# A change to a kernel

A Trainium2 kernel in Tile. Each change is traced through the code before it is run; then its result is given, and at the end why.

## The inputs

From the reference program:

~~~python
kernel_name = 'mk_conv_seq_d2_conv_nchw128_68a323'
~~~

The reference program's inputs, by name, type and shape:

~~~text
x: float32 [4, 128, 128, 128]
L0_conv_ln1_g: float32 [128]
L0_conv_ln1_b: float32 [128]
L0_conv_w_qkv: float32 [128, 384]
L0_conv_w_out: float32 [128, 128]
L0_conv_b_out: float32 [128]
L0_conv_ln2_g: float32 [128]
L0_conv_ln2_b: float32 [128]
L0_conv_w_p0: float32 [128, 256]
L0_conv_b_p0: float32 [256]
L0_conv_dw_k: float32 [256, 1, 5, 5]
L0_conv_bn_g: float32 [256]
L0_conv_bn_b: float32 [256]
L0_conv_w_p2: float32 [256, 128]
L0_conv_b_p2: float32 [128]
L1_conv_w1: float32 [128, 128, 3, 3]
L1_conv_w2: float32 [128, 128, 3, 3]
L1_conv_gamma1: float32 [128]
L1_conv_beta1: float32 [128]
L1_conv_gamma2: float32 [128]
L1_conv_beta2: float32 [128]
~~~

## The kernel

This version passes the check below. Parts that the changes do not touch are left out, as marked.

~~~python
from contextlib import ExitStack, nullcontext
import concourse.bass as bass
import concourse.tile as tile
from concourse import bass_isa, mybir
from concourse.masks import make_identity
from concourse._compat import with_exitstack
F32 = mybir.dt.float32
F8 = mybir.dt.float8e4
AF = mybir.ActivationFunctionType
ALU = mybir.AluOpType
AX = mybir.AxisListType
P = 128
HEADS = 4
HD = P // HEADS
RS = 16
STEP = RS - 2
NR = (P - RS) // STEP + 1
NT = RS * RS
RB = 4
LB = 8
NBLK = P // RB
NU2 = NBLK // 2
QW = P + 2
LN_EPS = 1e-5
BN_EPS = 1e-5
ROUND = 12582912.0
N_TAPS = 25
MAX_SCORE = 64.0
GR = 8
# ... lines 30 to 39 stand in the diff
@with_exitstack
def layers(
    ctx: ExitStack,
    tc: tile.TileContext,
    safe: bool,
    flag: bass.AP,
    x: bass.AP,
    ln1_g: bass.AP,
    ln1_b: bass.AP,
    w_qkv: bass.AP,
    w_out: bass.AP,
    b_out: bass.AP,
    ln2_g: bass.AP,
    ln2_b: bass.AP,
    w_p0: bass.AP,
    b_p0: bass.AP,
    dw_k: bass.AP,
    bn_g: bass.AP,
    bn_b: bass.AP,
    w_p2: bass.AP,
    b_p2: bass.AP,
    w1: bass.AP,
    w2: bass.AP,
    gamma1: bass.AP,
    beta1: bass.AP,
    gamma2: bass.AP,
    beta2: bass.AP,
    out: bass.AP,
):
    nc = tc.nc
    B = x.shape[0]
    PSUM = bass.MemoryType.PSUM
    tag = "s" if safe else "f"
    const = ctx.enter_context(tc.tile_pool(name=f"const_{tag}", bufs=1))
    dram = ctx.enter_context(
# ... lines 75 to 85 stand in the diff
    def vector(v, name):
        n = v.shape[0] // P
        t = vectors[:, used[0] : used[0] + n]
        used[0] += n
        nc.sync.dma_start(out=t, in_=v.rearrange("(h p) -> p h", p=P))
        return t
    nc.scalar.preload_act_table_set("natural_log_exp_and_others")
# ... lines 93 to 102 left out
    g1, b1 = vector(ln1_g, "g1"), vector(ln1_b, "b1")
# ... lines 104 to 106 left out
    g2, b2 = vector(ln2_g, "g2"), vector(ln2_b, "b2")
    wp0 = const.tile([P, 2, P], F32, name="wp0")
    nc.sync.dma_start(out=wp0, in_=w_p0.rearrange("p (h m) -> p h m", h=2))
    bp0 = vector(b_p0, "bp0")
    with (
        tc.tile_pool(name=f"prep_{tag}", bufs=1) as prep,
        tc.tile_pool(name=f"ps_p_{tag}", bufs=1, space=PSUM) as ps_p,
    ):
        center = prep.tile([P, P], F32, name="center")
        nc.vector.tensor_scalar(center, ident, -1.0 / P, None, ALU.add)
# ... lines 117 to 119 left out
        nc.tensor.matmul(pb[:, 0:1], wqkv[:, :P], b1, start=True, stop=True)
        nc.vector.tensor_copy(qb, pb[:, 0:1])
        bv = prep.tile([P, 1], F32, name="bv")
        nc.tensor.matmul(pb[:, 1:2], wqkv[:, 2 * P :], b1, start=True, stop=True)
        nc.vector.tensor_copy(bv, pb[:, 1:2])
        nc.tensor.matmul(pb[:, 2:3], wo, bv, start=True, stop=True)
        nc.vector.tensor_tensor(bo, pb[:, 2:3], bo, ALU.add)
        for h in range(2):
            nc.tensor.matmul(pb[:, 3 + h : 4 + h], wp0[:, h, :], b2, start=True, stop=True)
        nc.vector.tensor_tensor(bp0, pb[:, 3:5], bp0, ALU.add)
        nc.vector.tensor_scalar(wqkv, wqkv, g1, None, ALU.mult)
        nc.vector.tensor_scalar(wp0, wp0, g2, None, ALU.mult)
        for w in (wqkv, wp0.rearrange("p h m -> p (h m)")):
            n = w.shape[1]
            pw = ps_p.tile([P, 3 * P], F32, name="pw")
            nc.tensor.matmul(pw[:, :n], center, w, start=True, stop=True)
            nc.vector.tensor_copy(w, pw[:, :n])
    quad = const.tile([P, HEADS], F32, name="quad")
    nc.vector.tensor_reduce(quad, ident.rearrange("p (q d) -> p q d", d=32), AX.X, ALU.add)
    bands = [(b, i) for b in range(B) for i in range(NR)]
    units = [(b, 0, NG) for b in range(B - 1)] + [(B - 1, g, n) for g, n in ((0, 8), (8, 4), (12, 4))]
    sctx = ctx.enter_context(ExitStack())
# ... lines 142 to 151 stand in the diff
        )
        rp, op = pool("rp", 2), pool("op", 2)
        y2p = pool("y2p", 1)
        work, dev, xnp, xfp = pool("work", 1), pool("dev", 2), pool("xnp", 3), pool("xfp", 2)
        rowp = pool("rowp", 4, space=bass.MemoryType.DRAM)
        small = pool("small", 6)
        ps_s, ps_o, ps_m = (pool(n, k, space=PSUM) for n, k in (("ps_s", 1), ("ps_o", 1), ("ps_m", 3)))
# ... lines 159 to 247 stand in the diff
            ks = const.tile([P, 1], F32, name=f"kscale{n}")
            wq.append(q)
            kscale.append(ks)
            held = {}
            def load():
                held["w"] = scratch(9 * P)
                nc.sync.dma_start(out=held["w"], in_=w)
            def largest():
# ... lines 256 to 258 left out
                store(row[0:1, :P].rearrange("a p -> p a"), am)
            def spread():
                row = held["row"]
                held["am"] = dev.tile([P, 256], F32, name="rstd")[:, :P]
                nc.sync.dma_start(out=held["am"], in_=bass.AP(row.tensor, row.offset, [[0, P], [1, P]]))
            def scales():
                alpha = held["alpha"] = small.tile([P, 1], F32, name="alpha", bufs=2)
                nc.vector.tensor_reduce(alpha, held["am"], AX.X, ALU.max)
                nc.vector.tensor_scalar(alpha, alpha, 1e-12, None, ALU.add)
# ... lines 268 to 274 left out
            def to_int():
                nc.vector.tensor_scalar(held["w"], held["w"], ROUND, None, ALU.add)
# ... lines 277 to 283 left out
            return [load, largest, spread, clip_all, widen, to_int, to_f8]
# ... lines 285 to 291 left out
        def normalise(src, n, sel=None):
# ... lines 293 to 298 left out
                ps = ps_m.tile([P, 2, 256], F32, name="pm")
# ... lines 300 to 337 left out
            def scaled():
                xn = held.pop("xn")
                halves = [xn[:, hh * n // 2 : (hh + 1) * n // 2] for hh in range(2)]
                for hh, t in enumerate(halves):
                    by = held["all"][hh].rearrange("p q w -> p (q w)") if sel is not None else t
# ... lines 343 to 345 left out
        def store(out, in_):
            stores.append((out, in_))
        def flush(n, engine=nc.sync):
            for out, in_ in stores[:n]:
                engine.dma_start(out=out, in_=in_)
            del stores[:n]
# ... lines 352 to 385 left out
        def ln1_chunks(t, sel=None):
            chunks = []
            for at, (r, n) in enumerate(row_blocks(t)):
# ... lines 389 to 400 left out
                def project(m, hh, r=r, n=n // 2, held=held):
                    r = r + hh * n
                    pm = ps_m.tile([P, 512], F32, name="pm")
# ... lines 404 to 415 left out
        def post_begin(t):
            b, i = bands[t]
            rows = RS if i == NR - 1 else STEP
# ... lines 419 to 428 left out
        def post_chunks(t, sel=None):
            b, i = bands[t]
            chunks = []
            for at, (r, n) in enumerate(finished(t)):
# ... lines 433 to 436 left out
                def project(hh, r=r, n=n, at=at, held=held):
                    if hh == 0:
                        held["xf"] = xfp.tile([P, LB * P], F32, name="xf")
                    px = slice(hh * n // 2 * P, (hh + 1) * n // 2 * P)
                    pm = ps_m.tile([P, 512], F32, name="pm")
                    po = pm[:, : n // 2 * P]
                    product(po, wo, rows_of(ob[t], r + hh * n // 2, n // 2))
                    nc.vector.scalar_tensor_tensor(
                        held["xf"][:, px], po, bo, xr[t, at][:, px], ALU.add, ALU.add
                    )
                    if hh:
                        row = i * STEP + r
                        cut = min(n, GR - row % GR)
                        for a, z in ((0, cut), (cut, n)):
                            if z > a:
                                g, ro = divmod(row + a, GR)
                                store(
                                    xf_d[b].rearrange("p (h o g c) -> p h o g c", h=2, o=GR, c=P)[
                                        :, g // 8, ro : ro + z - a, g % 8, :
                                    ],
                                    held["xf"][:, a * P : z * P].rearrange("p (r c) -> p r c", c=P),
                                )
                def second(held=held, scaled=scaled):
                    held["xn"] = scaled()
                def p0(h, hh, r=r, n=n // 2, held=held):
                    row = i * STEP + r + hh * n
                    pm = ps_m.tile([P, 512], F32, name="pm")
# ... lines 464 to 586 stand in the diff
            def late(k):
                if k < early:
                    load(k, 2, 2, 0)
                    load(k, 1, 3, 1)
# ... lines 591 to 629 stand in the diff
            S = {}
            def begin():
                ob[t] = op.tile([P, RS, P], F32, name="ob")
            def queries(j, hs, r=0, n=RS):
                return qs[t][hs, r : r + n, j * STEP : j * STEP + RS]
            def region(src, j):
                return src[t][:, j].rearrange("p r c -> p (r c)")
            def values_in(j):
                two = range(j, min(j + 2, NR))
                pv = ps_m.tile([P, 2, 2, P], F32, name="pm")
                for m in range(len(two)):
# ... lines 641 to 645 left out
                nc.scalar.copy(v[:, : len(two)], pv[:, : len(two)])
                for m in range(len(two)):
                    S["v", j + m] = v[:, m]
            def scores(j):
                sc = [ps_s.tile([P, 2, 2, NT], F32, name=f"sc{p}") for p in range(2)]
                for kc in range(2):
                    for h in range(HEADS):
                        hs = slice(h * HD, (h + 1) * HD)
                        nc.tensor.matmul(
                            sc[h // 2][:, h % 2, kc, :].rearrange("p (r c) -> p r c", c=RS),
                            region(kr, j)[hs, kc * P : (kc + 1) * P], queries(j, hs),
# ... lines 657 to 659 left out
                for p in range(2):
                    pt = att.tile([P, 2, 2, NT], F32, name="pt")
                    nc.scalar.activation(pt, sc[p], AF.Exp)
                    S["pt", j].append(pt)
            def halves(j):
                S["sm", j] = []
                for p in range(2):
                    sm = sums.tile([P, 2, NT], F32, name=f"sm{p}")
                    pt = S["pt", j][p]
                    add = nc.vector.tensor_tensor if p else nc.gpsimd.tensor_tensor
                    add(sm, pt[:, :, 0, :], pt[:, :, 1, :], ALU.add)
                    S["sm", j].append(sm)
            def scores_safe(j):
# ... lines 673 to 677 left out
                for h in range(HEADS):
                    hs = slice(h * HD, (h + 1) * HD)
                    sc = ps_s.tile([P, 2, 2, NT], F32, name=f"sc{h % 2}")
# ... lines 681 to 706 left out
            def values(j):
                pt, v = S.pop(("pt", j)), S.pop(("v", j))
                po = ps_o.tile([P, 2, NT], F32, name="po")
                for kc in range(2):
                    for h in range(HEADS):
                        hs = slice(h * HD, (h + 1) * HD)
# ... lines 713 to 716 left out
                if not safe:
                    sm = S.pop(("sm", j))
                    for h in range(HEADS):
                        hs = slice(h * HD, (h + 1) * HD)
# ... lines 721 to 730 left out
                else:
                    rd = sums.tile([P, NT], F32, name="rd")
                    nc.vector.reciprocal(rd, po[:, 1, :])
# ... lines 734 to 737 left out
                if j:
                    seam = o[:, :, j * STEP : j * STEP + 2]
                    nc.gpsimd.tensor_tensor(seam, seam, part, ALU.add)
# ... lines 741 to 744 left out
        def beside(t, sel=None):
            one = list(early) if t else ln1_chunks(1)
            early[:] = ln1_chunks(t + 2) if t + 2 < T else []
            two = post_chunks(t - 1, sel) if t else []
            had = len(todo)
            if t >= 2:
                b, i = bands[t - 2]
                if i == NR - 1 and b < B - 1:
                    todo.extend(conv_steps(b))
                    share[0] = NR if b < B - 2 else 5
                elif b == B - 1 and i == 4:
                    todo.extend(conv_steps(B - 1))
                    share[0] = 2
                elif b == B - 1 and i == 6:
                    todo.extend(conv_steps(B))
                    share[0] = 1
            fresh = len(todo) > had
            n = len(todo) // share[0] if fresh else -(-len(todo) // max(share[0], 1))
            conv = [todo.pop(0) for _ in range(n)]
            share[0] -= 1
            a1, a2 = one if one else ([None] * 9,) * 2
            b1, b2 = two if two else ([None] * 11,) * 2
            if t == T:
                return [
                    *conv, *left, *b1[:2], *b2[:2], b1[2], b1[3], b2[2], b2[3], b1[4], b2[4], b1[5], b2[5],
                    b1[6], *b1[7:], b2[6], *b2[7:],
                ]
# ... lines 772 to 778 stand in the diff
            x2 = lambda: fetch(t, 1)
# ... lines 780 to 801 stand in the diff
                if s:
                    n = len(stores)
# ... lines 804 to 810 stand in the diff
            todo += one[n : n + 1] + two[max(n - 1, 0) : n]
        todo += band_matrices()
        share[0] = NR + 1
        for blk in row_blocks(0):
            xb[0, blk[0]] = load_rows(xp, "xt", 0, *blk)
        bng, bnb = vector(bn_g, "bng"), vector(bn_b, "bnb")
# ... lines 817 to 821 left out
        with nullcontext() if safe else tc.manual_schedule(engines=MANUAL):
            ln1_begin(0)
            sel = selector(scratch(4 * P))
            for steps in zip(*ln1_chunks(0, sel)):
                run(steps)
            last = None
            for t in range(T):
                flush(len(stores))
                scores, halves, values_in, values = attention(t)
                if t + 1 < T:
# ... lines 832 to 837 stand in the diff
                    halves(j)
                    if j == 0 and t:
                        post_begin(t - 1)
                    run(side[1])
                    if j % 2 == 0:
                        values_in(j)
# ... lines 844 to 847 left out
            assert not todo
            flush(len(stores))
            post_begin(T - 1)
            bctx.close()
            pools = [actx.enter_context(tc.tile_pool(name=f"late{n}_{tag}", bufs=n)) for n in (1, 2)]
            run(left)
            left.clear()
            flush(len(stores))
            rest = conv_rest(len(units) - 1, pools[0], pools[0], pools[1])
            run(beside(T, selector(pools[0].tile([P, 4 * P], F32, name="sel"))))
            flush(len(stores))
            rest()
    def affine(mean, var, n, gamma, beta, name):
        rs = const.tile([P, n], F32, name=f"rs{name}")
        nc.vector.tensor_scalar(rs, var, BN_EPS, None, ALU.add)
# ... lines 863 to 869 left out
    def batchnorm(st, gamma, beta, ks, times, name):
# ... lines 871 to 874 left out
        at = B * NBLK - 8
# ... lines 876 to 880 left out
        def most():
            nc.vector.bn_aggr(mv, st[:, :at, :].rearrange("p c s -> p (c s)"))
            half = at * RB * P / 2.0
# ... lines 884 to 902 left out
    with (
        nullcontext() if safe else tc.manual_schedule(engines=MANUAL),
        tc.tile_pool(name=f"bn0_{tag}", bufs=1) as bn0,
        tc.tile_pool(name=f"ps_q_{tag}", bufs=1, space=PSUM) as ps_q,
    ):
        nk = NCK * 2 * 4
# ... lines 909 to 936 left out
    if not safe:
        with (
            tc.tile_pool(name="prep2", bufs=1) as prep,
            tc.tile_pool(name="ps_p2", bufs=1, space=PSUM) as ps_p,
# ... lines 941 to 969 left out
    st1 = const.tile([P, B * NBLK, 6], F32, name="st1")
    st2 = const.tile([P, B * NBLK, 6], F32, name="st2")
# ... lines 972 to 979 left out
    U = 2 * RB * P
    units = [(b, h * GR + (k - 1) % GR) for b in range(B) for h in range(2) for k in range(GR)]
    conv_units = [(b, k) for b in range(B) for k in range(2 * GR)]
# ... lines 983 to 989 left out
    def conv3x3(pool, n, w):
        b, k = conv_units[n]
        pc = pool.tile([P, 2, RB, P], F32, name="pc")
        for h in range(2):
            for t in range(9):
                dy, dx = divmod(t, 3)
                r = first_row(k % GR + dy - 1) + k // GR * 8 + h * RB
                nc.tensor.matmul(
                    pc[:, h], w[:, t, :], q1[b][:, r : r + RB, dx : dx + P],
                    start=(t == 0), stop=(t == 8),
                )
        return pc.rearrange("p h r c -> p h (r c)")
    def stats_of(st, n, pc):
        for h in range(2):
            nc.vector.bn_stats(st[:, 2 * n + h, :], pc[:, h])
# ... lines 1005 to 1012 left out
    def gelu_stage():
        with (
            tc.tile_pool(name="ld", bufs=3) as ld,
            tc.tile_pool(name="bw", bufs=2) as bw,
            tc.tile_pool(name="ps_b", bufs=2, space=PSUM) as ps_b,
            tc.tile_pool(name="ps_c", bufs=2, space=PSUM) as ps_c,
        ):
            loaded, stores = {}, []
            def load(n):
                b, k = units[n]
                cv = ld.tile([P, 2, U], F32, name="cv")
                nc.sync.dma_start(
                    out=cv,
                    in_=cv_d[b][k // GR].rearrange("(h p) m g x -> p h (m g x)", p=P)[:, :, pixels(k % GR)],
                )
                loaded[n] = [cv]
# ... lines 1029 to 1033 left out
            def gelus(n):
                for px in (slice(0, U // 2), slice(U // 2, U)) if n == 0 else (slice(0, U),):
                    cv = loaded[n][0][:, :, px]
                    for h in range(2):
                        nc.scalar.activation(
                            cv[:, h], cv[:, h], AF.Gelu, bias=sh0[:, h : h + 1], scale=sc0[:, h : h + 1]
                        )
                    nc.scalar.activation(cv, cv, AF.Gelu)
            def second_projection(n):
                b, k = units[n]
                cv, xf = loaded.pop(n)
                pb = ps_b.tile([P, 2, RB * P], F32, name="pb")
                for m in range(2):
                    px = slice(m * RB * P, (m + 1) * RB * P)
                    for h in range(2):
                        nc.tensor.matmul(
                            pb[:, m], wp2[:, h, :], cv[:, h, px], start=(h == 0), stop=(h == 1)
                        )
                y = bw.tile([P, U], F32, name="y")
                by_phase = lambda t, e: t.rearrange("p (n e) -> p e n", e=NC)[:, 2 * e : 2 * e + 2]
                for e in range(2):
                    nc.vector.scalar_tensor_tensor(
                        by_phase(y, e), pb[:, e].rearrange("p (e n) -> p e n", e=2), bp2, by_phase(xf, e),
                        ALU.add, ALU.add,
                    )
                a = bw.tile([P, U], F32, name="a")
                nc.gpsimd.tensor_scalar(a, y, 1.0, 0.0, ALU.min, ALU.max)
                stores.append((id_d[b][:, pixels(k)], y))
                return a
            def quantise(n, a):
                b, k = units[n]
                nc.vector.tensor_scalar(a, a, 15.0, ROUND, ALU.mult, ALU.add)
                to_int(rows_in(q1[b], k), a)
            def keep(n, pc):
                b, k = conv_units[n]
                c = c1_s[:, pixels(k)] if b == B - 1 else bw.tile([P, U], F32, name="c1")
                nc.scalar.copy(c, pc.rearrange("p h n -> p (h n)"))
                if b < B - 1:
                    stores.append((c1_d[b][:, pixels(k)], c))
            for n in range(2):
                load(n)
            for n in range(2):
                load_xf(n)
# ... lines 1077 to 1083 stand in the diff
                while stores:
                    out_, in_ = stores.pop(0)
                    nc.sync.dma_start(out=out_, in_=in_)
# ... lines 1087 to 1099 stand in the diff
                nc.sync.dma_start(out=out_, in_=in_)
    def last_stages():
        with (
            tc.tile_pool(name="fp", bufs=3) as fp,
            tc.tile_pool(name="zp", bufs=4) as zp,
            tc.tile_pool(name="idp", bufs=8) as idp,
            tc.tile_pool(name="ps_d", bufs=4, space=PSUM) as ps_d,
        ):
            firsts, idt = {}, {}
            order = [
                m for k in range(NU2)
                for m in (*range((B - 1) * k, (B - 1) * (k + 1)), (B - 1) * NU2 + k)
            ]
            def load_first(n):
                b, k = units[n]
                if b == B - 1:
                    firsts[n] = c1_s[:, pixels(k)]
                else:
                    firsts[n] = fp.tile([P, U], F32, name="c1l")
                    nc.sync.dma_start(out=firsts[n], in_=c1_d[b][:, pixels(k)])
            def load_id(at):
                b, k = conv_units[order[at]]
                idt[at] = idp.tile([P, U], F32, name="idt")
                nc.sync.dma_start(out=idt[at], in_=id_d[b][:, pixels(k)])
# ... lines 1124 to 1130 stand in the diff
                    load_id(n // 4)
                if n < len(units):
                    a = firsts.pop(n)
                    parts = (slice(0, RB), slice(RB, 2 * RB)) if n == 0 else (slice(0, 2 * RB),)
# ... lines 1135 to 1144 stand in the diff
                    b, k = units[n]
                    for h in parts:
                        px = slice(h.start * P, h.stop * P)
                        nc.vector.tensor_scalar(a[:, px], a[:, px], 15.0, ROUND, ALU.min, ALU.add)
                        to_int(rows_in(q1[b], k)[:, h], a[:, px])
                if n == len(units) - 1:
                    most2()
            sc2, sh2 = rest2()
            stores = []
            for at, n in enumerate(order):
                b, k = conv_units[n]
                pc = conv3x3(ps_d, n, wq[1]).rearrange("p h n -> p (h n)") if b < B - 1 else c1_s[:, pixels(k)]
                z = zp.tile([P, U], F32, name="z")
                nc.scalar.activation(z, pc, AF.Identity, bias=sh2, scale=sc2)
                nc.vector.tensor_tensor(z, z, idt.pop(at), ALU.add)
                if at + 8 < len(order):
                    load_id(at + 8)
                nc.sync.dma_start(
                    out=out[b, :, k // GR * 64 + k % GR : k // GR * 64 + 64 : GR, :],
# ... lines 1164 to 1168 left out
def conv_seq_kernel(tc: tile.TileContext, *args: bass.AP):
    nc = tc.nc
    with tc.tile_pool(name="flag", bufs=1) as fp:
# ... lines 1172 to 1182 left out
def kernel(**inputs):
# ... lines 1184 to 1190 left out
    for name in _INS:
# ... lines 1192 to 1197 left out
        args.append(nc.dram_tensor(f"in_{name}_dram", a.shape, _mybir.dt.from_np(a.dtype), kind="ExternalInput").ap())
    args.append(nc.dram_tensor("out_0_dram", tuple(inputs["x"].shape), _mybir.dt.float32, kind="ExternalOutput").ap())
# ... lines 1200 to 1203 left out
~~~

## The check

Each version is built for the chip and then run in the instruction-level simulator with its race detector on. The run must end, and the outputs must be finite and agree with the reference within bounds. A version can fail by a data race, a semaphore race, a deadlock, NaN or inf, wrong values, a read of memory that it has not written, or a refusal by the build. The simulator fills memory that was never written with NaN and refuses most reads of bytes that still belong to an earlier tile. Tile gives a tile its slot at its first write; tiles of one tag take their slots in the order in which the code first writes them, while other ready work may be reordered; a deadlock over slots is found when the kernel is built.

## Change 1, to the kernel above

~~~diff
--- before.py
+++ after.py
@@ -30,10 +30,10 @@
 NG = P // GR
 NC = 4
 CW = P // NC
-CX = CW + 1
-KD = NC * (GR + 4)
+IW = P // 2
+KD = 2 * (GR + 4)
+NS = 16
 NCK = 8
-LAG = 4
 MANUAL = {mybir.EngineType.PE, mybir.EngineType.Activation, mybir.EngineType.DVE, mybir.EngineType.SP}
 def row_chunks(start, stop, n=RB):
     return [(r, min(n, stop - r)) for r in range(start, stop, n)]
@@ -75,11 +75,11 @@
         tc.tile_pool(name=f"dram_{tag}", bufs=1, space=bass.MemoryType.DRAM)
     )
     xf_d = [dram.tile([P, P * P], F32, name=f"xf_d{b}") for b in range(B)]
-    y2_d = [dram.tile([NC * GR, 2 * P, NG + 1, CX], F32, name=f"y2_d{b}") for b in range(B)]
+    y2_d = [dram.tile([2 * GR, 2 * P, NG + 1, IW], F32, name=f"y2_d{b}") for b in range(B)]
     cv_d = [dram.tile([2, 2 * P, 32, NG // 2, CW], F32, name=f"cv_d{b}") for b in range(B)]
-    dw_d = dram.tile([2 * NCK, KD, 2, 16 * 32], F32, name="dw_d")
-    pad_d = dram.tile([2 * GR + 3, 2 * NC + 3, 2 * P], F32, name="pad_d")
-    band_d = dram.tile([32, 2, KD, 2 * P], F32, name="band_d")
+    dw_d = dram.tile([NS, 4, 32, 4, 4 * 32], F32, name="dw_d")
+    pad_d = dram.tile([3 * GR - 1, 11, 2 * P], F32, name="pad_d")
+    band_d = dram.tile([32, 4, 32, 2 * P], F32, name="band_d")
     c1_d = [dram.tile([P, P * P], F32, name=f"c1_d{b}") for b in range(B - 1)]
     id_d = [dram.tile([P, P * P], F32, name=f"id_d{b}") for b in range(B)]
     vectors, used = const.tile([P, 24], F32, name="vectors"), [0]
@@ -142,10 +142,9 @@
     stp = sctx.enter_context(tc.tile_pool(name=f"st0_{tag}", bufs=1))
     st0 = stp.tile([P, NCK, 2, 4, len(units), 6], F32, name="st0")
     mvp = stp.tile([P, 2, NCK * 2 * 4], F32, name="mvp")
-    def chunk_stats(k):
-        flat = st0[:, k].rearrange("p a j n s -> p (a j) (n s)")
-        for m in range(8):
-            nc.vector.bn_aggr(mvp[:, :, 8 * k + m], flat[:, m, :])
+    def channel_stats(at):
+        flat = st0.rearrange("p k a j n s -> p (k a j) (n s)")
+        nc.vector.bn_aggr(mvp[:, :, at], flat[:, at, :])
     with ExitStack() as actx:
         pool = lambda name, bufs, **k: actx.enter_context(
             tc.tile_pool(name=f"{name}_{tag}", bufs=bufs, **k)
@@ -159,89 +158,87 @@
         bctx = actx.enter_context(ExitStack())
         pool = lambda name, bufs: bctx.enter_context(tc.tile_pool(name=f"{name}_{tag}", bufs=bufs))
         xp, yp, sums = pool("xp", 2), pool("yp", 2), pool("sums", 1)
-        up, cp = pool("up", 3), pool("cp", 2)
+        up, wp, cp = pool("up", 3), pool("wp", 4), pool("cp", 4)
         att, attn_t, attn_v = pool("att", 2 if safe else 4), pool("attn_t", 2), pool("attn_v", 2)
-        y2t = [[y2p.tile([P, RB, NC * CX], F32, name=f"y2_{h}{n}") for n in range(2)] for h in range(2)]
-        for t in (*y2t[0], *y2t[1]):
-            nc.gpsimd.memset(t, 0.0)
+        y2t = [[y2p.tile([P, RB, 2, IW], F32, name=f"y2_{h}{n}") for n in range(2)] for h in range(2)]
         stores = []
         xb, xr, yr, qs, kr, ob = {}, {}, {}, {}, {}, {}
         def scratch(n):
-            return up.tile([P, 4 * (NG + 1) * CX], F32, name="u")[:, :n]
+            return up.tile([P, 2 * NG * IW], F32, name="u")[:, :n]
         def band_matrices():
             held = {}
             def zeros():
-                zero = scratch(48 * CX)
+                zero = scratch(24 * IW)
                 nc.gpsimd.memset(zero, 0.0)
                 held["taps"] = taps = scratch(2 * P)[:N_TAPS]
                 nc.sync.dma_start(out=taps, in_=dw_k.rearrange("c o i j -> (o i j) c"))
-                n = (2 * GR + 3) * (2 * NC + 3) * 2 * P // P
+                n = (3 * GR - 1) * 11 * 2 * P // P
                 nc.sync.dma_start(
                     out=pad_d.rearrange("y x c -> (y x c)").rearrange("(p n) -> p n", p=P),
                     in_=zero[:, :n],
                 )
                 held["zero"] = zero
             def edges(b):
-                step = (NG + 1) * CX
-                for m, n, g in ((0, 2 * NC, 0), (2 * NC, 6 * NC, NG)):
+                step = (NG + 1) * IW
+                for m, n, g in ((0, 4, 0), (4, 2 * GR - 4, NG)):
                     n = 2 * n
                     nc.sync.dma_start(
                         out=bass.AP(
-                            y2_d[b].tensor, y2_d[b][m, 0, g, 0:1].offset, [[n * step, P], [step, n], [1, CX]]
+                            y2_d[b].tensor, y2_d[b][m, 0, g, 0:1].offset, [[n * step, P], [step, n], [1, IW]]
                         ),
-                        in_=held["zero"][:, : n * CX].rearrange("p (n x) -> p n x", x=CX),
+                        in_=held["zero"][:, : n * IW].rearrange("p (n x) -> p n x", x=IW),
                     )
             def padded_taps():
                 for dy in range(5):
                     nc.sync.dma_start(
-                        out=pad_d[GR - 1 + dy, NC - 1 : NC + 4, :],
+                        out=pad_d[GR - 1 + dy, 3:8, :],
                         in_=held["taps"][5 * dy : 5 * dy + 5, :],
                     )
-            def by_outputs(ro, a):
+            def by_outputs(ro):
                 for eo in range(NC):
                     nc.sync.dma_start(
-                        out=band_d[NC * ro + eo].rearrange("s (r a e) c -> a s r (e c)", a=2, e=2)[a],
+                        out=band_d[NC * ro + eo].rearrange("s (r e) c -> s r (e c)", e=2),
                         in_=bass.AP(
                             pad_d.tensor,
-                            pad_d[GR - 1 - ro, NC - 1 + 2 * (1 - a) - eo, 0:1].offset,
-                            [[NC * 2 * P, 2], [(2 * NC + 3) * 2 * P, GR + 4], [1, 4 * P]],
+                            pad_d[GR - 1 - ro, 3 - eo, 0:1].offset,
+                            [[2 * 2 * P, 4], [11 * 2 * P, 16], [1, 4 * P]],
                         ),
                     )
-            def load(c, s):
-                by_m = scratch(32 * 64)[:KD].rearrange("p (m c) -> p m c", m=32)
+            def load(i):
+                held[i] = by_m = scratch(32 * 64).rearrange("p (m c) -> p m c", m=32)
                 nc.sync.dma_start(
-                    out=by_m, in_=band_d[:, s, :, c : c + 64].rearrange("m p c -> p m c")
-                )
-                held[c, s] = by_m
-            def turn(c, s, half):
+                    out=by_m,
+                    in_=band_d[:, :, :, 64 * i : 64 * i + 64].rearrange("m s p c -> (s p) m c"),
+                )
+            def turn(i, half):
                 if half == 0:
-                    held["c"] = scratch(32 * 64)[:KD]
-                by_m, by_c = held[c, s], held["c"]
+                    held["c"] = scratch(32 * 64)
+                by_m, by_c = held[i], held["c"]
                 nc.vector.tensor_copy(
                     by_c[:, half * 1024 : half * 1024 + 1024].rearrange("p (c m) -> p m c", m=32),
                     by_m[:, :, 32 * half : 32 * half + 32],
                 )
                 if half:
-                    del held[c, s]
-                    nc.sync.dma_start(
-                        out=dw_d[c // 16 : (c + 64) // 16, :, s, :].rearrange("k p n -> p k n"),
-                        in_=by_c.rearrange("p (k n) -> p k n", n=16 * 32),
-                    )
+                    del held[i]
+                    for sh in range(4):
+                        nc.sync.dma_start(
+                            out=dw_d[:, i, :, sh, :].rearrange("k p n -> p k n"),
+                            in_=by_c[32 * sh : 32 * sh + 32].rearrange("p (k n) -> p k n", k=NS),
+                        )
             def several(*steps):
                 def run_all():
                     for s in steps:
                         s()
                 return run_all
             each = lambda f, args: [lambda a=a: f(*a) for a in args]
-            pieces = [(c, s) for c in range(0, 2 * P, 64) for s in range(2)]
             steps = [zeros, *each(edges, [(b,) for b in range(B)]), padded_taps, lambda: None]
-            steps += each(by_outputs, [(ro, a) for ro in range(GR) for a in range(2)])
-            steps += [lambda: None, lambda: load(*pieces[0])]
-            for n, p in enumerate(pieces):
+            steps += each(by_outputs, [(ro,) for ro in range(GR)])
+            steps += [lambda: None, lambda: load(0)]
+            for i in range(4):
                 steps.append(
-                    several(lambda p=p: turn(*p, 0), *each(load, pieces[n + 1 : n + 2]))
-                )
-                steps.append(lambda p=p: turn(*p, 1))
+                    several(lambda i=i: turn(i, 0), *each(load, [(i + 1,)] if i < 3 else []))
+                )
+                steps.append(lambda i=i: turn(i, 1))
             return steps
         def quantised(n, w):
             q = const.tile([P, 9, P], F8, name=f"wq{n}")
@@ -464,123 +461,124 @@
                     product(pm[:, : n * P], wp0[:, h, :], held["xn"][hh])
                     y = y2t[h].pop(0)
                     y2t[h].append(y)
-                    to = y[:, :n].rearrange("p r (a f x) -> p r a f x", a=2, x=CX)
-                    by = pm[:, : n * P].rearrange("p (r x a f) -> p r a f x", r=n, a=2, f=2)
                     nc.scalar.activation(
-                        to[:, :, 0, :, :CW], by[:, :, 0], AF.Identity, bias=bp0[:, h : h + 1]
-                    )
-                    nc.vector.tensor_scalar(
-                        to[:, :, 1, :, 1:], by[:, :, 1], bp0[:, h : h + 1], None, ALU.add
+                        y[:, :n],
+                        pm[:, : n * P].rearrange("p (r c e) -> p r e c", r=n, e=2),
+                        AF.Identity, bias=bp0[:, h : h + 1],
                     )
                     cut = min(n, GR - (row + 2) % GR)
                     for a, z in ((0, cut), (cut, n)):
                         if z > a:
                             g, r0 = divmod(row + 2 + a, GR)
                             store(
-                                y2_d[b][NC * r0 : NC * (r0 + z - a), h * P : (h + 1) * P, g, :].rearrange(
-                                    "q p x -> p q x"
+                                y2_d[b][2 * r0 : 2 * (r0 + z - a), h * P : (h + 1) * P, g, :].rearrange(
+                                    "m p x -> p m x"
                                 ),
-                                y[:, a:z].rearrange("p r (q x) -> p (r q) x", x=CX),
+                                y[:, a:z].rearrange("p r e x -> p (r e) x"),
                             )
                 chunks.append(
                     [lambda p=project: p(0), lambda p=project: p(1), squares, variance, deviation, spread, second]
                     + [lambda p=p0, h=h, hh=hh: p(h, hh) for hh in range(2) for h in range(2)]
                 )
             return chunks
-        def weights(wt, k, jj, n, dma):
-            for half in range(2):
-                dma(
-                    out=wt[64 * half : 64 * half + KD].rearrange("p s c m -> p s (c m)"),
-                    in_=dw_d[2 * k + half, :, :, 256 * jj : 256 * (jj + n)],
-                )
-        def depthwise(outs, wt, ut, n):
-            for j in range(n // 4):
-                for s in range(2):
-                    for half in range(2):
-                        hs = slice(64 * half, 64 * half + KD)
-                        for q in range(4):
-                            c = 4 * j + q
-                            nc.tensor.matmul(
-                                outs[half][32 * q : 32 * q + 32, j],
-                                wt[hs, s, c, :], ut[hs, c, : outs[half].shape[2], s : s + CW],
-                                start=(s == 0), stop=(s == 1),
-                            )
+        def depthwise(outs, wt, ut):
+            for s, (a, z) in ((1, (0, CW)), (0, (1, CW)), (3, (0, CW - 1)), (2, (0, CW))):
+                for i in range(4):
+                    hs = slice(32 * i, 32 * i + KD)
+                    for q in range(4):
+                        nc.tensor.matmul(
+                            outs[i][32 * q : 32 * q + 32, :, a:z],
+                            wt[hs, s, q, :], ut(q)[hs, :, 2 * a + s - 1 : 2 * z + s - 2 : 2],
+                            start=(s == 1), stop=(s == 2),
+                        )
         def fetch_input(ut, b, g, ch, below):
             n, ng = ut.shape[1:3]
-            rows = 4 if below else GR
-            for half in range(2):
-                to = ut[64 * half + NC * GR * below : 64 * half + NC * (GR * below + rows)]
-                src = y2_d[b][0 : NC * rows, ch + 16 * half : ch + 16 * half + n]
-                if ng > NG:
-                    m = (n * ng - below) * CX
+            m = 8 if below else 2 * GR
+            for i in range(4):
+                at = 32 * i + 2 * GR * below
+                c = 64 * i + ch
+                nc.sync.dma_start(
+                    out=ut[at : at + m].rearrange("p c g x -> p c (g x)"),
+                    in_=y2_d[b][:m, c : c + n, g + below : g + below + ng].rearrange("p c g x -> p c (g x)"),
+                )
+        def results(b, g, ng, i, k):
+            gh = -(-ng // 8)
+            return bass.AP(
+                cv_d[b].tensor,
+                cv_d[b][g // 8, 64 * i + 4 * k, 0, g % 8, 0:1].offset,
+                [[8 * CW, P], [2 * P * 32 * 8 * CW, gh], [1, ng // gh * CW]],
+            )
+        def stat(i, k, n):
+            return st0.rearrange("p k a j n s -> p (k a j) n s")[:, NS * i + k, n, :]
+        def conv_steps(n):
+            b, g0, ng = units[n]
+            nk = max(1, 8 // ng)
+            nu = max(1, ng // 8)
+            ahead = {16: 1, 8: 3, 4: 2}[ng]
+            steps, U, W = [], {}, {}
+            def load(at):
+                k = nk * at
+                W[at] = []
+                for m in range(nk):
+                    wt = wp.tile([P, 4, 4, 32], F32, name="w")
                     nc.sync.dma_start(
-                        out=to.rearrange("p c g x -> p (c g x)")[:, :m],
-                        in_=bass.AP(src.tensor, src.offset + below * CX, [src.ap[0], [1, m]]),
+                        out=wt.rearrange("p s c m -> p (s c m)"), in_=dw_d[k + m].rearrange("i p s n -> (i p) (s n)")
                     )
-                else:
-                    nc.sync.dma_start(
-                        out=to.rearrange("p c g x -> p c (g x)"),
-                        in_=src[:, :, g + below : g + below + ng].rearrange("p c g x -> p c (g x)"),
+                    W[at].append(wt)
+                nc_ = 4 * nk // nu
+                U[at] = []
+                for m in range(nu):
+                    ut = scratch(nc_ * ng * IW).rearrange("p (c g x) -> p c g x", c=nc_, g=ng)
+                    U[at].append(ut)
+                    for below in range(2):
+                        fetch_input(ut, b, g0, 4 * k + nc_ * m, below)
+            def products(at):
+                us, ws = U.pop(at), W.pop(at)
+                nc_ = 4 * nk // nu
+                sc = [ps_s.tile([P, 2, 2, NT], F32, name=f"sc{p}") for p in range(2)]
+                w = ng * CW
+                banks = [
+                    sc[i // 2][:, i % 2].rearrange("p a n -> p (a n)")[:, : nk * w] for i in range(4)
+                ]
+                for m in range(nk):
+                    depthwise(
+                        [t[:, m * w : (m + 1) * w].rearrange("p (g x) -> p g x", x=CW) for t in banks],
+                        ws[m],
+                        lambda q: us[(4 * m + q) // nc_][:, (4 * m + q) % nc_],
                     )
-        def conv_steps(n, ahead=2):
-            b, g0, ng = units[n]
-            nc_ = min(8, 64 // ng)
-            tiles = [(k, jj, c) for k in range(NCK) for jj in range(2) for c in range(0, 8, nc_)]
-            steps, U, W = [], {}, {}
-            nj = nc_ // 4
-            def load(at):
-                k, jj, c = tiles[at]
-                if c == 0:
-                    W[k, jj] = up.tile([P, 2, 8, 32], F32, name="w")
-                    weights(W[k, jj], k, jj, 1, nc.sync.dma_start)
-                gl = NG + 1 if ng == NG else ng
-                U[at] = ut = scratch(nc_ * gl * CX).rearrange("p (c g x) -> p c g x", c=nc_, g=gl)
-                for below in range(2):
-                    fetch_input(ut, b, g0, 32 * k + 8 * jj + c, below)
-            def products(at):
-                k, jj, c0 = tiles[at]
-                ut, wt = U.pop(at), W[k, jj]
-                pc = [ps_m.tile([P, nj, ng, CW], F32, name="pm") for _ in range(2)]
-                depthwise(pc, wt[:, :, c0:], ut, nc_)
-                for half in range(2):
-                    cv = cp.tile([P, nj, ng, CW], F32, name=f"c{half}")
-                    nc.scalar.copy(
-                        cv.rearrange("p j g x -> p (j g x)"), pc[half].rearrange("p j g x -> p (j g x)")
-                    )
-                    for j in range(nj):
-                        nc.vector.bn_stats(
-                            st0[:, k, half, 2 * jj + c0 // 4 + j, n, :], cv[:, j].rearrange("p g x -> p (g x)")
-                        )
-                        ch = 32 * k + 16 * half + 8 * jj + c0 + 4 * j
+                for i in range(4):
+                    cv = cp.tile([P, 2 * NT], F32, name="c")[:, : nk * w]
+                    (nc.vector.tensor_copy if i // 2 else nc.scalar.copy)(cv, banks[i])
+                    for m in range(nk):
+                        k = nk * at + m
+                        cm = cv[:, m * w : (m + 1) * w]
+                        nc.vector.bn_stats(stat(i, k, n), cm)
                         gh = -(-ng // 8)
-                        store(
-                            bass.AP(
-                                cv_d[b].tensor,
-                                cv_d[b][g0 // 8, ch, 0, g0 % 8, 0:1].offset,
-                                [[8 * CW, P], [2 * P * 32 * 8 * CW, gh], [1, ng // gh * CW]],
-                            ),
-                            cv[:, j].rearrange("p (h g) x -> p h (g x)", h=gh),
-                        )
+                        store(results(b, g0, ng, i, k), cm.rearrange("p (h n) -> p h n", h=gh))
             def begin():
                 for at in range(ahead):
                     load(at)
             steps.append(begin)
-            for at in range(len(tiles)):
+            for at in range(NS // nk):
                 def one(at=at):
-                    if at + ahead < len(tiles):
-                        load(at + ahead)
+                    if at not in U:
+                        load(at)
                     products(at)
+                    if at + ahead < NS // nk:
+                        later.append(lambda: load(at + ahead) if at + ahead not in U else None)
                 steps.append(one)
             return steps
         def conv_rest(n, w_t, u_t, c_t):
             b, g0, ng = units[n]
-            early = 3
+            early, nk = 2, 4
             def load(k, g, m, below):
-                fetch_input(U[k][:, :, g : g + m], b, g0 + g, 32 * k, below)
-            U = [u_t.tile([P, 16, ng, CX], F32, name=f"u{k}") for k in range(NCK)]
-            W = [w_t.tile([P, 2, 16, 32], F32, name=f"w{k}") for k in range(NCK)]
-            for k in range(NCK):
-                weights(W[k], k, 0, 2, nc.gpsimd.dma_start)
+                fetch_input(U[k][:, :, g : g + m], b, g0 + g, 4 * nk * k, below)
+            U = [u_t.tile([P, 4 * nk, ng, IW], F32, name=f"u{k}") for k in range(NS // nk)]
+            W = w_t.tile([P, NS, 4, 4, 32], F32, name="wr")
+            nc.gpsimd.dma_start(
+                out=W.rearrange("p k s c m -> p k (s c m)"),
+                in_=dw_d.rearrange("k i p s n -> (i p) k (s n)"),
+            )
             for k in range(early):
                 load(k, 0, 2, 0)
                 load(k, 0, 1, 1)
@@ -591,39 +589,44 @@
                 else:
                     load(k, 0, 4, 0)
                     load(k, 0, 4, 1)
-            def step(k):
-                sc = ps_s.tile([P, 2, 2, NT], F32, name=f"sc{k % 2}")
-                pc = [
-                    sc[:, half].rearrange("p a n -> p (a n)").rearrange("p (j g x) -> p j g x", j=4, g=ng)
-                    for half in range(2)
-                ]
-                depthwise(pc, W[k], U[k], 16)
-                for half in range(2):
-                    cv = c_t.tile([P, 4, ng, CW], F32, name=f"c{half}")
-                    nc.scalar.copy(
-                        cv.rearrange("p j g x -> p (j g x)"), pc[half].rearrange("p j g x -> p (j g x)")
+            def step(at):
+                w = ng * CW
+                if at % 2:
+                    banks = [ps_m.tile([P, 512], F32, name="pm") for _ in range(3)]
+                    banks.append(ps_o.tile([P, 2, NT], F32, name="po").rearrange("p a n -> p (a n)"))
+                else:
+                    sc = [ps_s.tile([P, 2, 2, NT], F32, name=f"sc{p}") for p in range(2)]
+                    banks = [sc[i // 2][:, i % 2].rearrange("p a n -> p (a n)") for i in range(4)]
+                for m in range(2):
+                    k = 2 * at + m
+                    depthwise(
+                        [t[:, m * w : (m + 1) * w].rearrange("p (g x) -> p g x", x=CW) for t in banks],
+                        W[:, k], lambda q: U[k // nk][:, 4 * (k % nk) + q],
                     )
-                    for j in range(4):
-                        nc.vector.bn_stats(
-                            st0[:, k, half, j, n, :], cv[:, j].rearrange("p g x -> p (g x)")
-                        )
-                    engine = (nc.sync, nc.scalar)[half]
-                    engine.dma_start(
+                for i in range(4):
+                    cv = c_t.tile([P, 2, w], F32, name=f"c{i}")
+                    (nc.vector.tensor_copy if i // 2 else nc.scalar.copy)(
+                        cv.rearrange("p m n -> p (m n)"), banks[i][:, : 2 * w]
+                    )
+                    for m in range(2):
+                        nc.vector.bn_stats(stat(i, 2 * at + m, n), cv[:, m])
+                    k = 2 * at
+                    (nc.scalar if i // 2 else nc.sync).dma_start(
                         out=bass.AP(
                             cv_d[b].tensor,
-                            cv_d[b][g0 // 8, 32 * k + 16 * half, 0, g0 % 8, 0:1].offset,
-                            [[8 * CW, P], [4 * 32 * 8 * CW, 4], [1, ng * CW]],
+                            cv_d[b][g0 // 8, 64 * i + 4 * k, 0, g0 % 8, 0:1].offset,
+                            [[8 * CW, P], [4 * 32 * 8 * CW, 2], [1, w]],
                         ),
-                        in_=cv.rearrange("p j g x -> p j (g x)"),
+                        in_=cv,
                     )
+                for i in range(4):
+                    for m in range(2):
+                        channel_stats(NS * i + 2 * at + m)
             def run_all():
-                for k in range(4):
+                for k in range(NS // nk):
                     late(k)
-                for k in range(NCK):
-                    step(k)
-                    chunk_stats(k)
-                    if k + 4 < NCK:
-                        late(k + 4)
+                for at in range(NS // 2):
+                    step(at)
             return run_all
         def attention(t):
             b, i = bands[t]
@@ -772,7 +775,7 @@
             c = [[] for _ in range(NR)]
             d = [[] for _ in range(NR)]
             twice = len(conv) > NR
-            for j in sorted((1, 3, 5, 7, 8, 4, 6, 2, 0)[: len(conv)]):
+            for j in sorted((4, 8, 2, 6, 0, 1, 5, 3, 7)[: len(conv)]):
                 c[j] = [conv.pop(0)]
                 d[j] = [conv.pop(0)] if twice and j and conv else []
             x1 = lambda: fetch(t, 0)
@@ -780,22 +783,25 @@
             f, left[:] = list(left), b2[7:]
             s1 = early[0][0] if early else None
             plan = [
-                ([a1[1]], [], f, [*c[0], a1[2]]),
+                ([a1[1]], [], f if fresh else [*c[0], *f], [a1[2], *(c[0] if fresh else [])]),
                 ([], [a1[3], *c[1]], [], [a2[0]]),
-                ([a2[1]], [a1[4]], b1[:2], [*c[2], a2[2]]),
+                ([a2[1]], [a1[4]], [*c[2], *b1[:2]], [a2[2]]),
                 ([], [a2[3], *c[3]], [], [b1[2]]),
-                ([b1[3]], [a2[4]], [*a1[5:], *b2[:2]], [*c[4], b1[4]]),
+                ([b1[3]], [a2[4]], [*c[4], *a1[5:], *b2[:2]], [b1[4]]),
                 ([], [b1[5], *c[5]], [], [b2[2]]),
-                ([b2[3]], [b1[6]], a2[5:], [*c[6], b2[4]]),
+                ([b2[3]], [b1[6]], [*c[6], *a2[5:]], [b2[4]]),
                 ([], [b2[5], x1, *c[7]], [], []),
-                ([], [b2[6], x2], b1[7:], [*c[8], s1]),
+                ([], [b2[6], x2], [*c[8], *b1[7:]], [s1]),
             ]
             if t == 0:
                 plan[0] = ([], [], [], [*c[0], *a1[:3]])
             if t <= NR:
                 left[:] = [*b1[9:], *b2[7:]]
                 full = (f[:3], f[3:], b1[:2], a1[5:7], a1[7:], b2[:2], a2[5:7], a2[7:], b1[7:9])
-                plan = [(one, two, w, four) for (one, two, three, four), w in zip(plan, full)]
+                plan = [
+                    (one, two, [*(c[j] if j % 2 == 0 and j + t else []), *w], four)
+                    for j, ((one, two, three, four), w) in enumerate(zip(plan, full))
+                ]
             return [(one, two, three, four + d[j]) for j, (one, two, three, four) in enumerate(plan)]
         def run(steps):
             for s in steps:
@@ -804,7 +810,7 @@
                     s()
                     flush(n)
         T = len(bands)
-        todo, share, left, early = [], [0], [], []
+        todo, share, left, early, later = [], [0], [], [], []
         wq, kscale = [], []
         one, two = quantised(0, w1), quantised(1, w2)
         for n in range(len(one) + 1):
@@ -832,6 +838,8 @@
                     ln1_begin(t + 1)
                 for j, side in enumerate(beside(t)):
                     scores(j)
+                    while later:
+                        later.pop(0)()
                     if last:
                         last()
                     run(side[0])
@@ -1077,7 +1085,8 @@
             gelus(0)
             before1()
             before2()
-            for n in range(len(units) + LAG):
+            lag = 3
+            for n in range(len(units) + lag):
                 if n + 2 < len(units):
                     load(n + 2)
                     load_xf(n + 2)
@@ -1087,13 +1096,13 @@
                 if n + 1 < len(units):
                     gelus(n + 1)
                 a = second_projection(n) if n < len(units) else None
-                if n >= LAG:
-                    pc = conv3x3(ps_c, n - LAG, wq[0])
+                if n >= lag:
+                    pc = conv3x3(ps_c, n - lag, wq[0])
                 if a is not None:
                     quantise(n, a)
-                if n >= LAG:
-                    stats_of(st1, n - LAG, pc)
-                    keep(n - LAG, pc)
+                if n >= lag:
+                    stats_of(st1, n - lag, pc)
+                    keep(n - lag, pc)
                 if n == len(units) - 1:
                     most1()
             for out_, in_ in stores:
@@ -1124,7 +1133,8 @@
             for n in range(2):
                 load_first(n)
             sc1, sh1 = rest1()
-            for n in range(len(units) + LAG):
+            lag = 4
+            for n in range(len(units) + lag):
                 if n + 2 < len(units):
                     load_first(n + 2)
                 if n % 4 == 3 and n // 4 < 8:
@@ -1135,10 +1145,10 @@
                     for h in parts:
                         px = slice(h.start * P, h.stop * P)
                         nc.scalar.activation(a[:, px], a[:, px], AF.Relu, bias=sh1, scale=sc1)
-                if n >= LAG:
-                    b, k = conv_units[n - LAG]
-                    pc = conv3x3(ps_d, n - LAG, wq[1])
-                    stats_of(st2, n - LAG, pc)
+                if n >= lag:
+                    b, k = conv_units[n - lag]
+                    pc = conv3x3(ps_d, n - lag, wq[1])
+                    stats_of(st2, n - lag, pc)
                     if b == B - 1:
                         nc.scalar.copy(c1_s[:, pixels(k)], pc.rearrange("p h n -> p (h n)"))
                 if n < len(units):
~~~

### Trace

1. Hunks in order.
- Constants: `IW`=64, `KD`=24, `NS`=16; `LAG` becomes the locals 3 and 4.
- DRAM: `y2_d` [16,256,17,64], `dw_d` [16,4,32,4,128], `pad_d` [23,11,256], `band_d` [32,4,32,256].
- `channel_stats(at)` replaces `chunk_stats`.
- Pools: tag `u` has 3 slots of 8 KiB, `w` 4 of 2 KiB, `c` 4 of 2 KiB; `y2t` shrinks and loses its memset.
- `band_matrices` is rebuilt over four column-pair shifts.
- `p0` writes `y2t` with one activation and stores by parity.
- `depthwise`, `fetch_input`, `conv_steps` and `conv_rest` use four row tiles and the `sc0`/`sc1` banks.
- `beside` moves the conv steps; the main loop drains `later` after `scores(j)`.
- The lag in `gelu_stage` goes from 4 to 3.

2. Band matrix bounds. `pad_d` row `GR-1-ro+r` peaks at 7+15=22 of 23, and the column `3-eo+2s+e` peaks at 3+6+1=10 of 11. The zero fill takes 23·11·256/128=506 columns, and `scratch(24 * IW)` has 1536. The edges are 4·256=128·8 runs for group 0 and 12·256=128·24 for group 16. All are in range.

3. Do the taps meet the right pixels? Pair `2n+s-1`, parity `e`, is pixel 4n+2s-2+e, and tap dx=2s+e-eo gives 4n+eo+dx-2, the same pixel. Slices: s=1 gives `0:63:2`, 32 elements; s=0 gives `1:62:2`, 31; s=3 gives `2:63:2`, 31; s=2 gives `1:64:2`, 32. These equal the output widths. `dw_d` at [k,i] holds channels 64i+4k+q, as `fetch_input` loads.

4. PSUM. `sc{p}` is two banks, so row tile i writes only its own bank i. By the Trainium skill's PSUM page a start clears bits over one bank and the quadrants written. The s=1 product covers the full width first, so s=0 and s=3 add to written columns. With nk=2 the m=0 sums are complete before m=1 starts. In `conv_rest` odd steps use three `pm` banks and `po`: again four separate banks. The largest product has 16·32=512 columns, one bank.

5. Statistics. The flat index 16i+k is channel 4(16i+k), matching the old flat 8k+4a+j. `channel_stats` is called for i in 0..3 and 2·at+m in 0..15, all 64. That index holds.

6. Slots. ng=16: two `u` tiles of 2·16·64=2048 elements per load, ahead 1; ng=8: one tile, ahead 3; ng=4: one tile and two `w`, ahead 2, so four `w`. Later loads wait for products already issued on PE. Could four `c` slots lock when two products run before a flush? The ACT copy of the second waits for the first's stores; these follow on SP behind loads that need only the first products. No cycle appears.

7. `later`: could a step pop `at` and a stale closure reload it? Only with two conv steps between drains, that is with `d`, needing `len(conv) > NR`. From the second half of the last image, conv is 8, 9 and 9 steps, so `twice` is false there.

8. Do the loads in `begin` follow the stores of the rows they read? `run` takes `n = len(stores)` before `s()` and does `flush(n)` after, so within `run` a step's own stores go out only after the next non-None step. The last step of `f` therefore leaves its store pending when the next step starts.

9. Take t=T-1. `bands[t - 2]` is i=6 of the last image, so `todo.extend(conv_steps(B))` with `share[0] = 1`. Unit B is (B-1, 8, 4), with 1+16/2=9 steps. `fresh` holds and n=9//1=9, so c[0] is `begin`. `plan[0]` is `([a1[1]], [], f, [a1[2], c[0]])`. Would `a1[2]` flush the store? `beside(T-2)` sets `early` to `[]`, since t+2<T is false, so at T-1 `one` is empty and a1 is `[None] * 9`. `run` tests `if s:`, so a1[2] does nothing.

10. `f` is `left`, set at T-2 as `b2[7:]` of `post_chunks(T-3)`, band 6: p0 steps in order (hh,h)=(0,0),(0,1),(1,0),(1,1). The last stores h=1, channels 128..255. Band 6 finishes rows 84..97, blocks of 8 and 6 by `LB`, so this step covers rows 95..97. `row + 2`=97 gives g=12, r0=1: m=2..7 of `y2_d[B-1]`, group 12.

11. What does `begin` read? `load(0)` and `load(1)` call `fetch_input` with g=8, ng=4. With below=1 it reads `y2_d[b][:8, c : c + n, 9:13]` for c=64i+ch. For i=2 and i=3 c is 128 or more, and group 12, m 2..7 is included: exactly the bytes whose store is still in the list. No earlier store writes them; the edges write only m 0..3 of group 0 and m 4..15 of group 16. The DMA is issued first, so tracking can only order the store after the load.

12. Was this already so before? The old `begin` followed `f` too, but loaded channels 32k+8jj+16·half with k=0, all under 32, so h=0. Those stores, from the (1,0) step, were flushed by the (1,1) step. The spread of i over all 256 channels makes the order matter now.

13. Lines 844 to 847, which run `side[2]` and `side[3]`, are left out, as is the body of `finished`; a flush there between the two runs would close the gap. No printed line does.

14. Rest: the `gelu_stage` lag of 3 has `conv3x3` of unit n-3 read a row group before and after; the Python order still puts `quantise(n-1)` before it. In `conv_rest` the early loads keep the old group ranges and follow a `flush(len(stores))`.

15. Weighing: the ordering in steps 9 to 11 is fixed by program order, so it would be met on every schedule: a load of `y2_d` rows not yet written. The likely first failure is a read of unwritten DRAM, with NaN spreading as the alternative label. Doubt remains only over the unseen lines.

Verdict before the run: it reads memory that it has not written, or goes out of bounds (chance of passing: 35 in 100).

### Result

The version produced NaN or inf.

~~~text
NonfiniteError: y2_d3_71 has 3072 nan elements, 18.75%
~~~

## Trying a fix

Steps 9 to 11 found this. In `y2_d3`, 16384 elements are the `below=1` load of unit `B`, 8·8·4·64, and 3072 NaN are m 2..7 of group 12, 6·8·64. `begin` must issue pending stores before loading, whatever the plan puts in front of it.

~~~diff
--- before.py
+++ after.py
@@ -557,4 +557,5 @@
                         store(results(b, g0, ng, i, k), cm.rearrange("p (h n) -> p h n", h=gh))
             def begin():
+                flush(len(stores))
                 for at in range(ahead):
                     load(at)
~~~

Every pending store now goes out before the first loads of a unit, so the tracked order is store, then load. The other images had a live `a1[2]` in front of `begin` and stay covered. The later `flush(n)` in `run` meets an empty list, which is harmless. No tile or space is added. What remains is a fault hidden behind this one, in `conv_rest` or the wrong-value bounds, neither reached yet. Chance of passing: 82 in 100.

The patched version passed the check.

The run confirms that issuing the pending stores first cures the fault; nothing ran on a chip. Every part of the change stays. The cause's "`begin` must issue pending stores" is too strict: `run` ends each step with `flush(n)`, so by the code a `lambda: None` before `c[0]` in `plan` would also do (not run); a `None` would not, since `run` skips it. The hunks were tested only together.

## Why change 1 failed

The rule is the code's program order: Tile can order a later store after a load, never before it, and a store that is still in `stores` has not yet been issued.

Before the change `begin` also came after `f` at t=T-1, but it read channels below 32, whose stores the last step of `f` had flushed.

A chip would load whatever the DRAM held there, so the convolution values could be wrong (not run).

The trace in hindsight. Steps 8 to 11 decided it, and they hold: the pending store, the empty `a1`, the rows of group 12 and the read of groups `9:13`. Step 12 rightly names what protected the old order.

Step 13 left open the lines that run `side[2]` and `side[3]` and the body of `finished`; the result shows that no flush there closed the gap. Step 15 has the right cause but the wrong first label: it expected a refused read of unwritten memory, with NaN as the alternative, and the check reported NaN.

To carry over. When a change moves a load or a flush, or widens what a load reads, and the stores to that buffer are queued in a Python list, list what is still unflushed at the load and check that no queued store covers the bytes it reads.
